# A change to a kernel

A Trainium2 kernel in Tile for eight cores. Each change is traced through the code before it is run; then its result is given, and at the end why.

## The inputs

From the reference program:

~~~python
kernel_name = 'mk_xattn_seq_d2_seqx_r4_f9a3ee'
~~~

The reference program's inputs, by name, type and shape, before any split over the cores:

~~~text
x: bfloat16 [128, 128, 256]
ctx_1024: bfloat16 [128, 128, 256]
mask_1x1xSxS2_fk1: bfloat16 [1, 1, 128, 128]
mask_Bx1x1xS2_fk0: bfloat16 [128, 1, 1, 128]
L0_xattn_mask: bfloat16 [256, 256]
L0_xattn_wq: bfloat16 [128, 16, 3]
L0_xattn_wk: bfloat16 [128, 16, 3]
L0_xattn_wv: bfloat16 [128, 16, 3]
L0_xattn_gamma: bfloat16 [128]
L0_xattn_beta: bfloat16 [128]
L1_xattn_mha1_wq: bfloat16 [256, 256]
L1_xattn_mha1_bq: bfloat16 [256]
L1_xattn_mha1_wk: bfloat16 [256, 256]
L1_xattn_mha1_bk: bfloat16 [256]
L1_xattn_mha1_wv: bfloat16 [256, 256]
L1_xattn_mha1_bv: bfloat16 [256]
L1_xattn_mha1_wo: bfloat16 [256, 256]
L1_xattn_mha1_bo: bfloat16 [256]
L1_xattn_mha2_wq: bfloat16 [256, 256]
L1_xattn_mha2_bq: bfloat16 [256]
L1_xattn_mha2_wk: bfloat16 [256, 256]
L1_xattn_mha2_bk: bfloat16 [256]
L1_xattn_mha2_wv: bfloat16 [256, 256]
L1_xattn_mha2_bv: bfloat16 [256]
L1_xattn_mha2_wo: bfloat16 [256, 256]
L1_xattn_mha2_bo: bfloat16 [256]
L1_xattn_ffn_w1: bfloat16 [256, 1024]
L1_xattn_ffn_b1: bfloat16 [1024]
L1_xattn_ffn_w2: bfloat16 [1024, 256]
L1_xattn_ffn_b2: bfloat16 [256]
L1_xattn_ln1_g: bfloat16 [256]
L1_xattn_ln1_b: bfloat16 [256]
L1_xattn_ln2_g: bfloat16 [256]
L1_xattn_ln2_b: bfloat16 [256]
L1_xattn_ln3_g: bfloat16 [256]
L1_xattn_ln3_b: bfloat16 [256]
~~~

## The kernel

This version passes the check below.

~~~python
from concourse import bass, mybir
from concourse.masks import make_identity
F32 = mybir.dt.float32
BF = mybir.dt.bfloat16
ACT = mybir.ActivationFunctionType
ALU = mybir.AluOpType
AX = mybir.AxisListType
NU = 8
LAG = 7
SHIFT2 = 30.0
SUM_LO, SUM_HI = 1e-30, 1e30
def input_shard_spec():
    ax = ("core_a", "core_b", "hbm")
    return {
        "x": (ax, None, None),
        "ctx_1024": (ax, None, None),
        "mask_Bx1x1xS2_fk0": (ax, None, None, None),
    }
class NS:
    pass
def bc(ap, n):
    return ap.unsqueeze(1).to_broadcast([128, n, ap.shape[1]])
def load_unit(tc, P, u, ins):
    nc = tc.nc
    ts = []
    for n, src in (("xp", "x"), ("cp", "ctx_1024")):
        t = P.io.tile([128, 2, 258], BF, name=n)
        nc.sync.dma_start(out=t[:, :, 1:257], in_=ins[src][bass.ds(2 * u, 2), :, :].rearrange("b c l -> c b l"))
        nc.gpsimd.tensor_copy(t[:, :, 0:258:257], t[:, :, 2:256:253])
        ts.append(t)
    return ts
def setup_a(tc, ins, P):
    nc = tc.nc
    W = NS()
    W.safe = False
    c = P.const
    W.ident = c.tile([128, 128], BF, name="ident")
    make_identity(nc, W.ident[:])
    wc = {}
    for n in ("wq", "wk", "wv"):
        wc[n] = c.tile([128, 16, 3], BF, name="w_c" + n)
        nc.scalar.dma_start(out=wc[n][:], in_=ins["L0_xattn_" + n][:, :, :])
    W.io0 = load_unit(tc, P, 0, ins)
    m0 = c.tile([128, 2, 256], BF, name="w_m0")
    nc.scalar.dma_start(out=m0[:], in_=ins["L0_xattn_mask"][:, :].rearrange("(t p) k -> p t k", p=128))
    W.g0 = c.tile([128, 128], BF, name="w_g0")
    nc.scalar.dma_start(out=W.g0[:], in_=ins["L0_xattn_gamma"][:].unsqueeze(0).to_broadcast([128, 128]))
    W.b0 = c.tile([128, 128], BF, name="w_b0")
    nc.scalar.dma_start(out=W.b0[:], in_=ins["L0_xattn_beta"][:].unsqueeze(0).to_broadcast([128, 128]))
    m8 = c.tile([128, 8], F32, name="m8")
    nc.gpsimd.memset(m8[:], 1.0)
    nc.gpsimd.affine_select(out=m8[:], in_=m8[:], pattern=[[-16, 8]], compare_op=ALU.is_ge, fill=0.0, base=0, channel_multiplier=1)
    nc.gpsimd.affine_select(out=m8[:], in_=m8[:], pattern=[[16, 8]], compare_op=ALU.is_ge, fill=0.0, base=15, channel_multiplier=-1)
    meo = c.tile([128, 2], F32, name="meo")
    nc.vector.tensor_reduce(out=meo[:], in_=m8[:].rearrange("p (g e) -> p e g", e=2), axis=AX.X, op=ALU.add)
    W.me, W.mo = meo[:, 0:1], meo[:, 1:2]
    for n in ("wq", "wk", "wv"):
        wt = c.tile([128, 3, 128], BF, name="ct" + n)
        ps = P.ps.tile([128, 3, 128], BF, name="ps_w", tag="a")
        for t in range(3):
            ex = P.tmp.tile([128, 8, 16], BF, name="ex")
            nc.vector.tensor_tensor(out=ex[:], in0=bc(wc[n][:, :, t], 8), in1=m8[:].unsqueeze(2).to_broadcast([128, 8, 16]), op=ALU.mult)
            nc.tensor.transpose(ps[:, t, :], ex[:].rearrange("p g i -> p (g i)"), W.ident[:])
        nc.vector.tensor_copy(wt[:], ps[:])
        setattr(W, "c" + n, wt)
    e0 = c.tile([128, 2, 256], BF, name="e0")
    nc.scalar.activation(e0[:], m0[:], ACT.Exp, scale=-1e9)
    W.ok = c.tile([128, 8], F32, name="okc")
    junk = P.tmp.tile([128, 128], BF, name="junk")
    nc.vector.tensor_scalar(junk[:], e0[:, 0, 128:256], 0.0, 0.0, op0=ALU.is_equal, op1=ALU.add, accum_out=W.ok[:, 0:1])
    nc.vector.tensor_scalar(junk[:], e0[:, 1, 0:128], 1.0, 0.0, op0=ALU.is_equal, op1=ALU.add, accum_out=W.ok[:, 1:2])
    ps = P.ps.tile([128, 2, 128], BF, name="ps_m", tag="a")
    for t in range(2):
        nc.tensor.transpose(ps[:, t, :], e0[:, t, t * 128:(t + 1) * 128], W.ident[:])
    W.e0d = c.tile([128, 2, 128], BF, name="e0d")
    nc.vector.tensor_copy(W.e0d[:], ps[:])
    W.eps = {}
    for e in (1e-5, 1e-6):
        W.eps[e] = c.tile([128, 1], F32, name="eps%d" % len(W.eps))
        nc.vector.memset(W.eps[e][:], e)
    W.va0 = [c.tile([128, 4, 8, 17], BF, name="va0_%d" % i) for i in range(3)]
    W.va1 = [c.tile([128, 2, 16, 17], BF, name="va1_%d" % i) for i in range(3)]
    W.va2 = [c.tile([128, 2, 16, 17], BF, name="va2_%d" % i) for i in range(3)]
    for v in W.va0 + W.va1 + W.va2:
        nc.gpsimd.memset(v[:], 1.0)
    return W
def setup_b(tc, ins, P, W):
    nc = tc.nc
    c = P.const
    def load(name, shape, ap, eng):
        t = c.tile(shape, BF, name="w_" + name)
        eng.dma_start(out=t[:], in_=ap)
        return t
    for k in ("mha1", "mha2"):
        for n in ("wk", "wq", "wv", "wo"):
            setattr(W, k + n, load(k + n, [128, 2, 256], ins["L1_xattn_%s_%s" % (k, n)][:, :].rearrange("(t p) f -> p t f", p=128), nc.scalar if k == "mha1" else nc.sync))
    rows = c.tile([28, 128], BF, name="vrows")
    names = ["mha1_bq", "mha1_bk", "mha1_bv", "mha2_bq", "mha2_bk", "mha2_bv", "ln1_g", "ln1_b", "ln2_g", "ln2_b"]
    r = 0
    W.col = {}
    for i, n in enumerate(names):
        nc.gpsimd.dma_start(out=rows[r:r + 2, :], in_=ins["L1_xattn_" + n][:].rearrange("(t p) -> t p", p=128))
        W.col[n] = r
        r += 2
    nc.gpsimd.dma_start(out=rows[r:r + 8, :], in_=ins["L1_xattn_ffn_b1"][:].rearrange("(t p) -> t p", p=128))
    W.col["ffn_b1"] = r
    m2 = load("m2", [16, 128], ins["mask_Bx1x1xS2_fk0"][:, 0, 0, :], nc.gpsimd)
    mb = load("mb", [128, 128], ins["mask_1x1xSxS2_fk1"][0, 0, 0:1, :].to_broadcast([128, 128]), nc.gpsimd)
    brow = c.tile([1, 3, 256], BF, name="brow")
    for i, n in enumerate(("mha1_bo", "mha2_bo", "ffn_b2")):
        nc.gpsimd.dma_start(out=brow[:, i, :], in_=ins["L1_xattn_" + n][:].unsqueeze(0))
    W.w1 = load("w1", [128, 2, 1024], ins["L1_xattn_ffn_w1"][:, :].rearrange("(t p) f -> p t f", p=128), nc.sync)
    W.w2 = load("w2", [128, 8, 256], ins["L1_xattn_ffn_w2"][:, :].rearrange("(t p) f -> p t f", p=128), nc.sync)
    W.g3 = load("g3", [128, 256], ins["L1_xattn_ln3_g"][:].unsqueeze(0).to_broadcast([128, 256]), nc.gpsimd)
    W.b3 = load("b3", [128, 256], ins["L1_xattn_ln3_b"][:].unsqueeze(0).to_broadcast([128, 256]), nc.gpsimd)
    ps = P.ps.tile([128, 28], BF, name="ps_v", tag="a")
    nc.tensor.transpose(ps[:], rows[:], W.ident[0:28, 0:28])
    W.cols = c.tile([128, 28], F32, name="cols")
    nc.vector.tensor_copy(W.cols[:], ps[:])
    colsb = c.tile([128, 28], BF, name="colsb")
    nc.vector.tensor_copy(colsb[:], W.cols[:])
    W.ones2 = c.tile([128, 128], BF, name="ones2")
    nc.vector.memset(W.ones2[:], 0.0)
    nc.vector.memset(W.ones2[0:1, :], 1.0)
    W.brows = c.tile([128, 3, 256], BF, name="brows")
    nc.vector.memset(W.brows[:], 0.0)
    for i, k in enumerate(("mha1", "mha2")):
        ps = P.ps.tile([1, 256], F32, name="ps_b", tag="a")
        cv = W.col[k + "_bv"]
        for t in range(2):
            nc.tensor.matmul(ps[:], colsb[:, cv + t:cv + t + 1], getattr(W, k + "wo")[:, t, :], start=(t == 0), stop=(t == 1))
        nc.vector.tensor_tensor(out=W.brows[0:1, i, :], in0=ps[:], in1=brow[:, i, :], op=ALU.add)
    nc.vector.tensor_copy(W.brows[0:1, 2, :], brow[:, 2, :])
    ps = P.ps.tile([128, 16], BF, name="ps_m2", tag="a")
    nc.tensor.transpose(ps[:], m2[:], W.ident[0:16, 0:16])
    W.m2c = c.tile([128, 16], F32, name="m2c")
    nc.vector.tensor_scalar(W.m2c[:], ps[:], -1e9, -SHIFT2, op0=ALU.mult, op1=ALU.add)
    mf = load("mf", [128, 128], ins["mask_1x1xSxS2_fk1"][0, 0, :, :], nc.gpsimd)
    junk = P.tmp.tile([128, 128], BF, name="junk")
    nc.vector.scalar_tensor_tensor(junk[:], mf[:], 1.0, mb[:], op0=ALU.mult, op1=ALU.is_equal, accum_out=W.ok[:, 2:3])
    W.mb = mb
    pieces = (-3992977408.0, -7012352.0, -10240.0)
    assert sum(pieces) == -4e9
    pid3 = c.tile([128, 4], F32, name="pid3")
    nc.gpsimd.iota(pid3[:], pattern=[[-32, 4]], base=0, channel_multiplier=1, allow_small_or_imprecise_dtypes=True)
    sel = c.tile([128, 3, 4], F32, name="sel")
    for i in range(3):
        nc.vector.tensor_scalar(sel[:, i, :], pid3[:], float(i), pieces[i], op0=ALU.is_equal, op1=ALU.mult)
    val = c.tile([128, 1], F32, name="val")
    nc.vector.tensor_reduce(out=val[:], in_=sel[:], axis=AX.XY, op=ALU.add)
    W.crow = c.tile([128, 512], BF, name="crow")
    nc.vector.memset(W.crow[:], 1.0)
    nc.vector.tensor_scalar(W.crow[:], W.crow[:], val[:], None, op0=ALU.mult)
    mm = c.tile([128, 1], F32, name="mm")
    nc.vector.tensor_reduce(out=mm[:], in_=mb[:], axis=AX.X, op=ALU.min)
    W.mmb = c.tile([128, 1], F32, name="mmb")
    nc.vector.tensor_scalar(W.mmb[:], mm[:], 1e9, None, op0=ALU.mult)
def rstd_of(nc, P, W, mv, n, eps):
    ln = P.st.tile([128, 4], F32, name="ln")
    nc.scalar.activation(ln[:, 0:n], mv[:, 0:n, 1], ACT.Ln, bias=W.eps[eps][:])
    rs = P.st.tile([128, 4], F32, name="rs")
    nc.scalar.activation(rs[:, 0:n], ln[:, 0:n], ACT.Exp, scale=-0.5)
    return rs
def masked_pair(nc, P, W, qf, shape, tag):
    qe = P.w.tile(shape, BF, name="qe" + tag)
    qo = P.w.tile(shape, BF, name="qo" + tag)
    nc.vector.tensor_scalar(qe[:], qf[:], W.me, None, op0=ALU.mult)
    nc.gpsimd.tensor_scalar(qo[:], qf[:], W.mo, 1.0, op0=ALU.mult, op1=ALU.mult)
    return qe, qo
def rc_of(P, W, u, o):
    if W.safe:
        return P.st.tile([128, 16], F32, name="src")[:]
    return P.rc[:, 96 * u + o:96 * u + o + 16]
def layer0(tc, P, W, u, ins):
    nc = tc.nc
    xp, cp = W.io0 if u is P.u0 else load_unit(tc, P, u, ins)
    psq = P.ps.tile([128, 2, 256], F32, name="psq", tag="a")
    for t in range(3):
        nc.tensor.matmul(psq[:], W.cwq[:, t, :], xp[:, :, t:t + 256], start=(t == 0), stop=(t == 2))
    qf = P.w.tile([128, 2, 256], BF, name="qf0")
    nc.scalar.copy(qf[:], psq[:])
    qe, qo = masked_pair(nc, P, W, qf, [128, 2, 256], "0")
    yield
    psk = P.ps.tile([128, 2, 256], F32, name="psk", tag="a")
    for t in range(3):
        nc.tensor.matmul(psk[:], W.cwk[:, t, :], cp[:, :, t:t + 256], start=(t == 0), stop=(t == 2))
    kf = P.w.tile([128, 2, 256], BF, name="kf0")
    nc.vector.tensor_copy(kf[:], psk[:])
    yield
    psv = P.ps.tile([128, 4, 128], F32, name="psv", tag="a")
    for b in range(2):
        for kt in range(2):
            for t in range(3):
                nc.tensor.matmul(psv[:, b * 2 + kt, :], cp[:, b, kt * 128 + t:kt * 128 + t + 128], W.cwv[:, t, :], start=(t == 0), stop=(t == 2))
    va = W.va0[0 if W.safe else u % 3]
    nc.scalar.copy(va[:, :, :, 0:16], psv[:].rearrange("p k (h d) -> p k h d", d=16))
    yield
    pt0, pt1 = {}, {}
    sc = float(8.0 ** -0.5)
    def scores0(b, half):
        s = P.ps2.tile([128, 2, 512], F32, name="s2", tag="s")
        for e, q in ((0, qe), (1, qo)):
            for gi in range(2):
                r = 32 * (2 * half + gi)
                nc.tensor.matmul(s[:, gi, e * 256:(e + 1) * 256], kf[r:r + 32, b, 0:128], q[r:r + 32, b, :], start=True, stop=True)
        p = P.pt.tile([128, 4, 256], BF, name="pt0")
        nc.scalar.activation(p[:].rearrange("p (g e) q -> p g (e q)", g=2), s[:], ACT.Exp, scale=sc)
        nc.gpsimd.tensor_tensor(out=p[:, :, 0:128], in0=p[:, :, 0:128], in1=bc(W.e0d[:, 0, :], 4), op=ALU.mult)
        pt0[b, half] = p
    def scores1(half):
        s = P.ps2.tile([128, 2, 512], F32, name="s2", tag="s")
        for b in range(2):
            for e, q in ((0, qe), (1, qo)):
                for gi in range(2):
                    r = 32 * (2 * half + gi)
                    o = (b * 2 + e) * 128
                    nc.tensor.matmul(s[:, gi, o:o + 128], kf[r:r + 32, b, 128:256], q[r:r + 32, b, 128:256], start=True, stop=True)
        p = P.pt.tile([128, 8, 128], BF, name="pt1")
        nc.scalar.activation(p[:].rearrange("p (g e) q -> p g (e q)", g=2), s[:], ACT.Exp, scale=sc)
        nc.gpsimd.tensor_tensor(out=p[:], in0=p[:], in1=bc(W.e0d[:, 1, :], 8), op=ALU.mult)
        pt1[half] = p
    for args in () if W.safe else ((0,), (1,), (0, 0), (0, 1), (1, 0), (1, 1)):
        (scores1 if len(args) == 1 else scores0)(*args)
        yield
    psc = P.ps.tile([128, 4, 128], BF, name="psc", tag="a")
    for b in range(2):
        for t in range(2):
            nc.tensor.transpose(psc[:, b * 2 + t, :], cp[:, b, 1 + t * 128:129 + t * 128], W.ident[:])
    cT = P.l.tile([128, 4, 128], BF, name="cT")
    nc.vector.tensor_copy(cT[:], psc[:])
    yield
    xr = P.w.tile([128, 4, 128], F32, name="xr")
    mv = P.st.tile([128, 4, 2], F32, name="mv")
    bs = P.st.tile([128, 4, 6], F32, name="bs")
    for b in range(2):
        po = P.ps.tile([128, 16, 17], F32, name="po", tag="a")
        for qt in range(2):
            for h in range(8):
                if W.safe:
                    r, q = 32 * (h // 2), (qe, qo)[h % 2]
                    pT = safe_head(nc, P, W, q[r:r + 32, b, qt * 128:(qt + 1) * 128], kf[r:r + 32, b, :], W.M0[:, qt, :], sc)
                    for kt in range(2):
                        nc.tensor.matmul(po[:, qt * 8 + h, :], pT[:, kt, :], va[:, b * 2 + kt, h, :], start=(kt == 0), stop=(kt == 1))
                    continue
                half, ge = h // 4, h % 4
                nc.tensor.matmul(po[:, qt * 8 + h, :], pt0[b, half][:, ge, qt * 128:(qt + 1) * 128], va[:, b * 2, h, :], start=True, stop=(qt == 0))
                if qt == 1:
                    nc.tensor.matmul(po[:, qt * 8 + h, :], pt1[half][:, (ge // 2) * 4 + b * 2 + ge % 2, :], va[:, b * 2 + 1, h, :], start=False, stop=True)
        psx = P.ps.tile([128, 2, 128], BF, name="psx", tag="a")
        for qt in range(2):
            nc.tensor.transpose(psx[:, qt, :], xp[:, b, 1 + qt * 128:129 + qt * 128], W.ident[:])
        rc = rc_of(P, W, u, 16 * b)
        nc.vector.reciprocal(rc, po[:, :, 16])
        on = P.w.tile([128, 16, 16], F32, name="on0")
        nc.vector.tensor_tensor(out=on[:], in0=po[:, :, 0:16], in1=rc.unsqueeze(2).to_broadcast([128, 16, 16]), op=ALU.mult)
        nc.vector.tensor_tensor(out=xr[:, 2 * b:2 * b + 2, :], in0=psx[:], in1=on[:].rearrange("p (t h) d -> p t (h d)", t=2), op=ALU.add)
        yield
        for qt in range(2):
            nc.vector.bn_stats(out=bs[:, 2 * b + qt, :], in_=xr[:, 2 * b + qt, :])
        for qt in range(2):
            nc.vector.bn_aggr(out=mv[:, 2 * b + qt, :], in_=bs[:, 2 * b + qt, :])
    yield
    rs = rstd_of(nc, P, W, mv, 4, 1e-5)
    yield
    z = P.w.tile([128, 4, 128], BF, name="z0")
    for i in range(4):
        nc.vector.tensor_scalar(z[:, i, :], xr[:, i, :], mv[:, i, 0:1], rs[:, i:i + 1], op0=ALU.subtract, op1=ALU.mult)
    x1 = P.l.tile([128, 4, 128], BF, name="x1")
    nc.vector.tensor_tensor(out=x1[:], in0=z[:], in1=bc(W.g0[:], 4), op=ALU.mult)
    nc.vector.tensor_tensor(out=x1[:], in0=x1[:], in1=bc(W.b0[:], 4), op=ALU.add)
    return x1, cT
def mha(tc, P, W, u, k, xq, xkv):
    nc = tc.nc
    first = k == "mha1"
    wq, wk, wv, wo = (getattr(W, k + n) for n in ("wq", "wk", "wv", "wo"))
    xq4 = xq[:].rearrange("p (b t) c -> p b t c", b=2)
    xk4 = xkv[:].rearrange("p (b t) c -> p b t c", b=2)
    def proj(w, x4, bias, name):
        ps = P.ps.tile([128, 2, 2, 128], F32, name="psp", tag="a")
        for t in range(2):
            for dt in range(2):
                nc.tensor.matmul(ps[:, t, :, :], w[:, dt, t * 128:(t + 1) * 128], x4[:, :, dt, :], start=(dt == 0), stop=(dt == 1))
        o = P.w.tile([128, 2, 2, 128], BF, name=name)
        cb = W.col[k + bias]
        nc.vector.tensor_tensor(out=o[:].rearrange("p t b c -> p t (b c)"), in0=ps[:].rearrange("p t b c -> p t (b c)"),
                                in1=W.cols[:, cb:cb + 2].unsqueeze(2).to_broadcast([128, 2, 256]), op=ALU.add)
        return o
    qf = proj(wq, xq4, "_bq", "qf" + k)
    yield
    kf = proj(wk, xk4, "_bk", "kf" + k)
    qe, qo = masked_pair(nc, P, W, qf, [128, 2, 2, 128], k)
    yield
    psv = P.ps.tile([128, 2, 256], F32, name="psv1", tag="a")
    for b in range(2):
        for dt in range(2):
            nc.tensor.matmul(psv[:, b, :], xk4[:, b, dt, :], wv[:, dt, :], start=(dt == 0), stop=(dt == 1))
    if first:
        va = W.va1[0 if W.safe else u % 3]
        nc.scalar.copy(va[:, :, :, 0:16], psv[:].rearrange("p b (h d) -> p b h d", d=16))
    else:
        va = W.va2[0 if W.safe else u % 3]
        nc.scalar.copy(va[:, :, :, 0:16], psv[:].rearrange("p b (h d) -> p b h d", d=16))
    yield
    ats = []
    for b in range(2):
        pts = []
        for half in () if W.safe else range(2):
            s = P.ps2.tile([128, 2, 512], F32, name="s2", tag="s")
            if first:
                for gi in range(2):
                    r = 32 * (2 * half + gi)
                    nc.tensor.matmul(s[:, gi, :], W.mb[r:r + 3, :], W.crow[r:r + 3, :], start=True, stop=False)
            for t in range(2):
                for e, q in ((0, qe), (1, qo)):
                    for gi in range(2):
                        r = 32 * (2 * half + gi)
                        o = (t * 2 + e) * 128
                        nc.tensor.matmul(s[:, gi, o:o + 128], kf[r:r + 32, t, b, :], q[r:r + 32, t, b, :], start=not first, stop=(not first or (t == 1 and e == 1)))
            p = P.pt.tile([128, 2, 4, 128], BF, name="ptm")
            bias = W.mmb[:] if first else W.m2c[:, 2 * u + b:2 * u + b + 1]
            nc.scalar.activation(p[:].rearrange("p g e q -> p g (e q)"), s[:], ACT.Exp, scale=0.25, bias=bias)
            pts.append(p)
            yield
        po = P.ps.tile([128, 16, 17], F32, name="po1", tag="a")
        for h in range(16):
            t, g, e = h // 8, (h % 8) // 2, h % 2
            if W.safe:
                r, q = 32 * g, (qe, qo)[e]
                pT = safe_head(nc, P, W, q[r:r + 32, t, b, :], kf[r:r + 32, t, b, :], (W.M1 if first else W.M2[b])[:], 0.25)
                nc.tensor.matmul(po[:, h, :], pT[:, 0, :], va[:, b, h, :], start=True, stop=True)
                continue
            nc.tensor.matmul(po[:, h, :], pts[g // 2][:, g % 2, t * 2 + e, :], va[:, b, h, :], start=True, stop=True)
        rc = rc_of(P, W, u, (32 if first else 64) + 16 * b)
        nc.vector.reciprocal(rc, po[:, :, 16])
        at = P.w.tile([128, 16, 16], BF, name="at" + k)
        nc.vector.tensor_tensor(out=at[:], in0=po[:, :, 0:16], in1=rc.unsqueeze(2).to_broadcast([128, 16, 16]), op=ALU.mult)
        ats.append(at)
    yield
    psT = P.ps.tile([128, 4, 128], BF, name="psT", tag="a")
    for b in range(2):
        for t in range(2):
            nc.tensor.transpose(psT[:, b * 2 + t, :], ats[b][:, 8 * t:8 * t + 8, :].rearrange("p h d -> p (h d)"), W.ident[:])
    aT = P.w.tile([128, 4, 128], BF, name="aT" + k)
    nc.vector.tensor_copy(aT[:], psT[:])
    yield
    psy = P.ps.tile([128, 2, 256], F32, name="psy", tag="a")
    for b in range(2):
        nc.tensor.matmul(psy[:, b, :], W.ones2[:], W.brows[:, 0 if first else 1, :], start=True, stop=False)
        for t in range(2):
            nc.tensor.matmul(psy[:, b, t * 128:(t + 1) * 128], xq[:, b * 2 + t, :], W.ident[:], start=False, stop=False)
        for t in range(2):
            nc.tensor.matmul(psy[:, b, :], aT[:, b * 2 + t, :], wo[:, t, :], start=False, stop=(t == 1))
    z = yield from norm(tc, P, W, psy, "1" if first else "2")
    yield
    name = "ln1" if first else "ln2"
    psz = P.ps.tile([128, 2, 2, 128], BF, name="psz", tag="a")
    for b in range(2):
        for t in range(2):
            nc.tensor.transpose(psz[:, b, t, :], z[:, b, t * 128:(t + 1) * 128], W.ident[:])
    o = P.l.tile([128, 4, 128], BF, name="o" + name)
    o4 = o[:].rearrange("p (b t) c -> p b t c", b=2)
    cg, cb = W.col[name + "_g"], W.col[name + "_b"]
    for t in range(2):
        nc.vector.tensor_scalar(o4[:, :, t, :], psz[:, :, t, :], W.cols[:, cg + t:cg + t + 1], W.cols[:, cb + t:cb + t + 1], op0=ALU.mult, op1=ALU.add)
    return o
def norm(tc, P, W, psy, tag):
    nc = tc.nc
    ys = P.w.tile([128, 2, 256], F32, name="ys")
    nc.scalar.copy(ys[:], psy[:])
    yield
    bs = P.st.tile([128, 4, 6], F32, name="bs")
    mv = P.st.tile([128, 4, 2], F32, name="mv")
    for b in range(2):
        nc.vector.bn_stats(out=bs[:, b, :], in_=ys[:, b, :])
    for b in range(2):
        nc.vector.bn_aggr(out=mv[:, b, :], in_=bs[:, b, :])
    yield
    rs = rstd_of(nc, P, W, mv, 2, 1e-6)
    yield
    z = P.w.tile([128, 2, 256], BF, name="z" + tag)
    for b in range(2):
        nc.vector.tensor_scalar(z[:, b, :], ys[:, b, :], mv[:, b, 0:1], rs[:, b:b + 1], op0=ALU.subtract, op1=ALU.mult)
    return z
def ffn(tc, P, W, u, x2):
    nc = tc.nc
    x4 = x2[:].rearrange("p (b t) c -> p b t c", b=2)
    hT = P.w.tile([128, 8, 2, 128], BF, name="hT")
    cb = W.col["ffn_b1"]
    for mp in range(4):
        ps = P.ps.tile([128, 2, 2, 128], F32, name="psh", tag="a")
        for i in range(2):
            m = 2 * mp + i
            for dt in range(2):
                nc.tensor.matmul(ps[:, i, :, :], W.w1[:, dt, m * 128:(m + 1) * 128], x4[:, :, dt, :], start=(dt == 0), stop=(dt == 1))
        for i in range(2):
            m = 2 * mp + i
            if mp % 2 == 0:
                nc.scalar.activation(hT[:, m, :, :], ps[:, i, :, :], ACT.Relu, bias=W.cols[:, cb + m:cb + m + 1])
            else:
                nc.vector.tensor_scalar(hT[:, m, :, :], ps[:, i, :, :], W.cols[:, cb + m:cb + m + 1], 0.0, op0=ALU.add, op1=ALU.max)
        yield
    psy = P.ps.tile([128, 2, 256], F32, name="psy", tag="a")
    for b in range(2):
        nc.tensor.matmul(psy[:, b, :], W.ones2[:], W.brows[:, 2, :], start=True, stop=False)
        for t in range(2):
            nc.tensor.matmul(psy[:, b, t * 128:(t + 1) * 128], x2[:, b * 2 + t, :], W.ident[:], start=False, stop=False)
        for m in range(8):
            nc.tensor.matmul(psy[:, b, :], hT[:, m, b, :], W.w2[:, m, :], start=False, stop=(m == 7))
    z = yield from norm(tc, P, W, psy, "3")
    yield
    o = P.w.tile([128, 2, 256], BF, name="ofin")
    nc.gpsimd.tensor_tensor(out=o[:], in0=z[:], in1=bc(W.g3[:], 2), op=ALU.mult)
    nc.gpsimd.tensor_tensor(out=o[:], in0=o[:], in1=bc(W.b3[:], 2), op=ALU.add)
    return o
def send(tc, P, u, o, out):
    nc = tc.nc
    every = P.ev.tile([128, 8, 2, 256], BF, name="every")
    with tc.collective(replica_groups=[list(range(8))], shared_outs=[every[:]], sems=1) as cc:
        (recv,) = cc.sems
        inc = cc.remote_dma_broadcast_einops(every[:].rearrange("p r b l -> p r (b l)"), o.rearrange("p b l -> p (b l)"), remote_sem=recv, repeat="R p f -> S p R f")
        cc.wait_inc(recv, inc, acquire=[every[:]])
    dst = out[:, :, :].rearrange("(r n) c l -> n c r l", r=8)
    for b in range(2):
        nc.sync.dma_start(out=dst[2 * u + b], in_=every[:, :, b, :])
def verdict(tc, P, W):
    nc = tc.nc
    n = 96 * NU
    junk = P.tmp.tile([128, n], F32, name="junkr")
    nc.vector.tensor_scalar(junk[:], P.rc[:], 1.0 / SUM_HI, 0.0, op0=ALU.is_ge, op1=ALU.add, accum_out=W.ok[:, 3:4])
    nc.vector.tensor_scalar(junk[:], P.rc[:], 1.0 / SUM_LO, 0.0, op0=ALU.is_le, op1=ALU.add, accum_out=W.ok[:, 4:5])
    tot = P.st.tile([128, 1], F32, name="tot")
    nc.vector.tensor_reduce(out=tot[:], in_=W.ok[:, 0:5], axis=AX.X, op=ALU.add)
    good = P.const.tile([128, 2], BF, name="good")
    nc.vector.tensor_scalar(good[:], tot[:].to_broadcast([128, 2]), float(2 * n + 3 * 128), None, op0=ALU.is_equal)
    goods = P.const.tile([128, 8, 2], BF, name="goods")
    with tc.collective(replica_groups=[list(range(8))], shared_outs=[goods[:]], sems=1) as cc:
        (recv,) = cc.sems
        inc = cc.remote_dma_broadcast_einops(goods[:], good[:], remote_sem=recv, repeat="R p f -> S p R f")
        cc.wait_inc(recv, inc, acquire=[goods[:]])
    ones = P.const.tile([128, 1], BF, name="onec")
    nc.vector.memset(ones[:], 1.0)
    ps = P.ps.tile([1, 8], F32, name="ps_g", tag="a")
    nc.tensor.matmul(ps[:], ones[:], goods[:, :, 0], start=True, stop=True)
    sm = P.st.tile([1, 1], F32, name="sm")
    nc.vector.tensor_reduce(out=sm[:], in_=ps[:], axis=AX.X, op=ALU.add)
    cnt = P.const.tile([1, 1], mybir.dt.int32, name="cnt")
    nc.vector.tensor_copy(cnt[:], sm[:])
    return cnt
def safe_head(nc, P, W, q, k, mask, scale):
    n = k.shape[1]
    s = P.ps.tile([128, n], F32, name="ss", tag="s")
    nc.tensor.matmul(s[:], q, k, start=True, stop=True)
    lg = P.w.tile([128, n], F32, name="lg")
    nc.vector.scalar_tensor_tensor(lg[:], s[:], scale, mask, op0=ALU.mult, op1=ALU.add)
    mx = P.st.tile([128, 1], F32, name="mx")
    nc.vector.tensor_reduce(out=mx[:], in_=lg[:], axis=AX.X, op=ALU.max)
    nc.vector.tensor_scalar(lg[:], lg[:], mx[:], None, op0=ALU.subtract)
    p = P.w.tile([128, n], BF, name="sp")
    nc.scalar.activation(p[:], lg[:], ACT.Exp)
    pT = P.ps.tile([128, n // 128, 128], BF, name="spT", tag="t")
    for t in range(n // 128):
        nc.tensor.transpose(pT[:, t, :], p[:, t * 128:(t + 1) * 128], W.ident[:])
    o = P.w.tile([128, n // 128, 128], BF, name="pTs")
    nc.vector.tensor_copy(o[:], pT[:])
    return o
def safe_pass(tc, P, W, ins, out):
    nc = tc.nc
    W.safe = True
    W.M0 = P.const.tile([128, 2, 256], F32, name="M0")
    W.M1 = P.const.tile([128, 128], F32, name="M1")
    t0 = P.w.tile([128, 2, 256], BF, name="t0")
    nc.sync.dma_start(out=t0[:], in_=ins["L0_xattn_mask"][:, :].rearrange("(t p) k -> p t k", p=128))
    nc.vector.tensor_scalar(W.M0[:], t0[:], -1e9, None, op0=ALU.mult)
    t1 = P.w.tile([128, 128], BF, name="t1")
    nc.sync.dma_start(out=t1[:], in_=ins["mask_1x1xSxS2_fk1"][0, 0, :, :])
    nc.vector.tensor_scalar(W.M1[:], t1[:], -1e9, None, op0=ALU.mult)
    res = P.const.tile([128, 2 * NU, 256], BF, name="res")
    with tc.For_i(0, NU, 1) as i:
        W.M2 = []
        for b in range(2):
            t2 = P.w.tile([128, 128], BF, name="t2")
            nc.sync.dma_start(out=t2[:], in_=ins["mask_Bx1x1xS2_fk0"][bass.ds(2 * i + b, 1), 0, 0, :].to_broadcast([128, 128]))
            m = P.w.tile([128, 128], F32, name="M2")
            nc.vector.tensor_scalar(m[:], t2[:], -1e9, None, op0=ALU.mult)
            W.M2.append(m)
        g = body(tc, P, W, i, ins)
        try:
            while True:
                next(g)
        except StopIteration as e:
            nc.vector.tensor_copy(res[:, bass.ds(2 * i, 2), :], e.value[:])
    for u in range(NU):
        send(tc, P, u, res[:, 2 * u:2 * u + 2, :], out)
def unit(tc, P, W, u, ins, out):
    o = yield from body(tc, P, W, u, ins)
    if u == NU - 1:
        P.cnt = verdict(tc, P, W)
    yield
    send(tc, P, u, o[:], out)
def body(tc, P, W, u, ins):
    x1, cT = yield from layer0(tc, P, W, u, ins)
    yield
    o1 = yield from mha(tc, P, W, u, "mha1", x1, x1)
    yield
    o2 = yield from mha(tc, P, W, u, "mha2", o1, cT)
    yield
    return (yield from ffn(tc, P, W, u, o2))
def run(gens, lag, at_step):
    live, step = [], 0
    gens = list(gens)
    while gens or live:
        if step in at_step:
            at_step[step]()
        if gens and step % lag == 0:
            live.append(gens.pop(0))
        for g in list(live):
            try:
                next(g)
            except StopIteration:
                live.remove(g)
        step += 1
def kernel(tc, ins, outs):
    nc = tc.nc
    P = NS()
    with tc.sbuf_pool(name="const", bufs=1) as P.const:
        with (
            tc.sbuf_pool(name="tmp", bufs=2) as P.tmp,
            tc.sbuf_pool(name="io", bufs=4) as P.io,
            tc.sbuf_pool(name="w", bufs=2) as P.w,
            tc.sbuf_pool(name="l", bufs=4) as P.l,
            tc.sbuf_pool(name="st", bufs=12) as P.st,
            tc.sbuf_pool(name="pt", bufs=6) as P.pt,
            tc.sbuf_pool(name="ev", bufs=3) as P.ev,
            tc.psum_pool(name="ps", bufs=4) as P.ps,
            tc.psum_pool(name="ps2", bufs=2) as P.ps2,
        ):
            P.rc = P.const.tile([128, 96 * NU], F32, name="rcs")
            nc.scalar.preload_act_table_set("natural_log_exp_and_others")
            P.u0 = 0
            W = setup_a(tc, ins, P)
            gens = [unit(tc, P, W, u, ins, outs[0]) for u in range(NU)]
            run(gens, LAG, {4: lambda: setup_b(tc, ins, P, W)})
        good = nc.values_load(P.cnt[:], min_val=0, max_val=1024)
        with tc.If(good < 1024):
            with (
                tc.sbuf_pool(name="s_const", bufs=1) as P.const,
                tc.sbuf_pool(name="s_io", bufs=1) as P.io,
                tc.sbuf_pool(name="s_w", bufs=1) as P.w,
                tc.sbuf_pool(name="s_l", bufs=2) as P.l,
                tc.sbuf_pool(name="s_st", bufs=4) as P.st,
                tc.sbuf_pool(name="s_ev", bufs=2) as P.ev,
                tc.psum_pool(name="s_ps", bufs=2) as P.ps,
            ):
                P.u0 = None
                safe_pass(tc, P, W, ins, outs[0])
~~~

## The check

Each version is built for the chip and then run in the instruction-level simulator with its race detector on. The run must end, and the outputs must be finite and agree with the reference within bounds. A version can fail by a data race, a semaphore race, a deadlock, NaN or inf, wrong values, a read of memory that it has not written, or a refusal by the build. The simulator fills memory that was never written with NaN and refuses most reads of bytes that still belong to an earlier tile. Tile gives a tile its slot at its first write; tiles of one tag take their slots in the order in which the code first writes them, while other ready work may be reordered; a deadlock over slots is found when the kernel is built.

## Change 1, to the kernel above

~~~diff
--- before.py
+++ after.py
@@ -6,7 +6,7 @@
 ALU = mybir.AluOpType
 AX = mybir.AxisListType
 NU = 8
-LAG = 7
+LAG = 3
 SHIFT2 = 30.0
 SUM_LO, SUM_HI = 1e-30, 1e30
 def input_shard_spec():
~~~

### Trace

1. The diff has one hunk: `LAG = 7` becomes `LAG = 3`. `run` uses it in `step % lag == 0`, so unit u makes its first trip at step 3u instead of 7u. No shape, index or semaphore line changes. What changes is the interleaving of code order, and with it the order or the spacing of first writes in the tags that the units share (`ps` tag "a" with 4 slots, `ps2` tag "s" with 2, the `w`, `l`, `pt`, `io`, `st` and `ev` tags) and the sharing of `va0`, `va1`, `va2` by `u % 3`.

2. Segments of one unit, counted from the yields, starting at 0.
   - `layer0`: 0 q, 1 k, 2 v into `va0`, 3 to 8 scores, 9 `psc` and `cT`, 10 first `po`, 11 second `po`, 12 statistics, 13 `rstd_of`, 14 `x1`.
   - `mha1`: 15 q, 16 k, 17 v, 18 to 21 scores, with the first `po1` in 20, 22 second `po1`, 23 `aT`, 24 `psy`, 25, 26, 27 `z`, 28 `psz`.
   - `mha2`: 29 q, 30 k, 31 v, and so on to 42.
   - `ffn`: 43 to 51. `send` is 52.

   All eight units are live from step 21.

3. Does the sharing of `va0` by `u % 3` now overwrite values too early? Unit 0 writes `va0[0]` at step 2 and reads it at steps 10 and 11. Unit 3 starts at step 9 and writes `va0[0]` at step 11. The loop `for g in list(live)` runs unit 0 before unit 3, so the last read precedes the write in code order by a few lines. Units 4 and 7 have the same offsets. `va1` is written in segment 17 and last read in 22, five segments against nine. `va2` matches it. No value is lost here.

4. Can `qe0`, `qo0` and `kf0` (pool `w`, 2 slots) block? They live from segments 0 and 1 to segment 8. Unit 2 wants slots at steps 6 and 7, while unit 0 reads until step 8. Unit 2's `psk` (tag "a") is held until `kf` can be written. Unit 0's scores at steps 7 and 8 need tag "s" and `pt0`, not tag "a". Unit 2's first scores come at step 9, behind unit 0's last. This wait ends, since other ready work may go ahead.

5. `pt0` has 6 slots and takes 4 per unit. Unit 0 fills steps 5 to 8, unit 1 steps 8 to 11. Unit 1's third tile, at step 10, needs unit 0's first `po` group of step 10, which precedes it in code. `pt1` has 6 slots, two per unit: unit 3 at step 12 needs unit 0's release at step 11. Both advance.

6. `cT = P.l.tile(...)` has 4 slots in pool `l`. It is written in segment 9 and read in `mha2` through `xk4 = xkv[:]...`: by the k projection in segment 30 and by `nc.tensor.matmul(psv[:, b, :], xk4[:, b, dt, :], wv[:, dt, :], ...)` in segment 31. It therefore lives 22 segments. At lag 3 the fifth `cT`, unit 4's, comes at step 12 + 9 = 21, and its slot is free only after unit 0's segment 31 at step 31.

7. What does the blocked `cT` write hold? `psc` is tag "a" and already written by the transposes. Its only reader is `nc.vector.tensor_copy(cT[:], psc[:])`, so `psc` keeps a bank until the copy runs. In code order the `psc` first writes are:
   - unit 4: step 21
   - unit 5: step 24
   - unit 6: step 27
   - unit 7: step 21 + 9 = 30

   Every `cT` slot belongs to units 0 to 3, and the first release among them is unit 0's, at step 31. None of these four `psc` tiles can be released before it.

8. Does unit 0's reader escape? At step 30 unit 0 runs first, so its k projection `psp` precedes unit 7's `psc` and can use the remaining slot. At step 31 unit 0 needs `psv = P.ps.tile([128, 2, 256], F32, name="psv1", tag="a")`, whose first write follows unit 7's `psc` in tag order. The pool is `tc.psum_pool(name="ps", bufs=4)`, so the four held `psc` tiles take all of it. `psv1` waits for a `psc`; the `psc` of unit 4 waits for a `cT` slot; unit 0's `cT` waits for the `psv1` matmuls. The cycle is closed, and reordering of other work cannot open it, because first writes within one tag keep code order.

9. At the old lag unit 4 reaches `psc` at step 28 + 9 = 37, after unit 0's step 31, so that cycle had no start. At lag 3 the margin is missed by one step at unit 7, which is enough.

10. Remaining places: `x1` lives segments 14 to 24 in 4 slots, against a reuse distance of 12, and closes. Pool sizes do not change, so no space question arises. `send` keeps its unit order.

11. Weighing: values survive the interleaving, as traced for the `va` tiles. The slot cycle over tag "a" and `cT` is certain on any schedule that keeps tag order, and it is met when the kernel is built. The forecast is a deadlock over slots.

Verdict before the run: it deadlocks (chance of passing: 4 in 100).

### Result

The version deadlocked.

~~~text
concourse.bass_interp.DeadlockException: Deadlock detected!
Tile cT_1378 (needed by I-1379, InstTensorCopy from kernel.py::230) is waiting for a slot of tag 'cT' (without tag= or offset=, a tile's tag is its name) of pool 'l' (bufs=4); all of that tag's slots are held by cT_1096, cT_506, cT_680, cT_873.
Tile psv1_2294 (needed by I-2295, InstMatmult from kernel.py::296) is waiting for a slot of tag 'a' of pool 'ps' (bufs=4); all of that tag's slots are held by psc_1373, psc_1695, psc_1994, psc_2287.
Tile ptm_2518 (needed by I-2519, InstActivation from kernel.py::321) is waiting for a slot of tag 'ptm' (without tag= or offset=, a tile's tag is its name) of pool 'pt' (bufs=6); all of that tag's slots are held by ptm_2163, ptm_2261, ptm_2274, ptm_2345, ptm_2406, ptm_2457.
Tile s2_2560 (needed by I-2561, InstMatmult from kernel.py::312) is waiting for a slot of tag 's' of pool 'ps2' (bufs=2); all of that tag's slots are held by s2_2509, s2_2547.
If the tiles on a line above must be live at the same time, raise bufs= for their tag or give some of them another tag.
Core 0, ins I-1701, InstTensorCopy from kernel.py::230 deadlocked waiting for instruction I-1379, InstTensorCopy from kernel.py::230 to start in instruction I-1701
Core 0, ins I-2000, InstTensorCopy from kernel.py::230 deadlocked waiting for instruction I-1701, InstTensorCopy from kernel.py::230 to start in instruction I-2000
Core 0, ins I-2296, InstMatmult from kernel.py::296 deadlocked waiting for instruction I-2295, InstMatmult from kernel.py::296 to start in instruction I-2296
Core 0, ins I-2297, InstMatmult from kernel.py::296 deadlocked waiting for instruction I-2296, InstMatmult from kernel.py::296 to start in instruction I-2297
Core 0, ins I-2299, InstTensorCopy from kernel.py::302 deadlocked waiting for instruction I-2298, InstMatmult from kernel.py::296 to complete in instruction I-2299
[cut]
~~~

## Trying a fix

Steps 6 to 8 found it: cT_1378 is unit 4's, psv1_2294 is unit 0's, and psc_1373, psc_1695, psc_1994 and psc_2287 belong to units 4 to 7. `LAG = 3` needs eight live `cT` slots; giving only `cT` eight avoids quadrupling the growth across pool `l`.

~~~diff
--- before.py
+++ after.py
@@ -227,5 +227,5 @@
         for t in range(2):
             nc.tensor.transpose(psc[:, b * 2 + t, :], cp[:, b, 1 + t * 128:129 + t * 128], W.ident[:])
-    cT = P.l.tile([128, 4, 128], BF, name="cT")
+    cT = P.ct.tile([128, 4, 128], BF, name="cT")
     nc.vector.tensor_copy(cT[:], psc[:])
     yield
@@ -529,4 +529,5 @@
             tc.sbuf_pool(name="w", bufs=2) as P.w,
             tc.sbuf_pool(name="l", bufs=4) as P.l,
+            tc.sbuf_pool(name="ct", bufs=8) as P.ct,
             tc.sbuf_pool(name="st", bufs=12) as P.st,
             tc.sbuf_pool(name="pt", bufs=6) as P.pt,
@@ -548,4 +549,5 @@
                 tc.sbuf_pool(name="s_w", bufs=1) as P.w,
                 tc.sbuf_pool(name="s_l", bufs=2) as P.l,
+                tc.sbuf_pool(name="s_ct", bufs=2) as P.ct,
                 tc.sbuf_pool(name="s_st", bufs=4) as P.st,
                 tc.sbuf_pool(name="s_ev", bufs=2) as P.ev,
~~~

Eight units write eight `cT` tiles, so none waits and every `psc` is released. Four more slots of 1 KiB bring the main pools to roughly 198 KiB per partition, below 208. A hidden shortage remains at step 47: unit 0 wants `ys` while units 2 and 7 hold both slots. Their releases need only `st` and `z` tiles, no bank of tag "a", so that wait ends. Likely passes. Chance of passing: 88 in 100.

The patched version passed the check.

The run confirms that the four-slot limit on `cT` was the fault and that the forecast's `ys` wait ends; the patched version was not run on a chip. The patch cures the fault and keeps `LAG = 3`, giving up 4 KiB per partition. "`LAG = 3` needs eight live `cT` slots" is too strong: eight tiles are live in code order, but by count five slots leave three `psc` tiles waiting and one bank free. No run tested five.

## Why change 1 failed

The deciding rule is the one stated with the check: first writes within a tag keep code order. Unit 0's `psv1` therefore cannot be written before unit 7's `psc`, which takes the fourth bank of tag "a", even though the matmuls on `psv1` would free a `cT` slot. At `LAG = 7` unit 4 reaches `psc` at step 37, after unit 0's last read of `cT` at step 31, so no `psc` had to wait for a `cT` slot.

On a chip. The build stops while the instructions are being ordered, so no program exists and nothing reaches a chip.

The trace in hindsight. Step 8 decided it, on the counts of steps 6 and 7. The deciding steps 6, 7 and 8 hold. The first result settles the doubt whether reordering could open the cycle: it did not. The patched version passes at `LAG = 3`, which bears out step 3 on the values and step 4 on the wait for `qe0`, `qo0` and `kf0`. Step 10 leaves out two waits: at step 47 unit 0 wants a `ys` slot while units 2 and 7 hold both, and unit 3, next in that tag, must wait for unit 7's slot, released at step 48. Both waits end, because the holders are released without a new bank of tag "a".

To carry over. When the lag between software-pipelined units is shortened, compare each tile's lifetime in steps with slots times lag if a unit writes the tag once, and list the first writes in code order if it writes the tag more often, as with `ys`; where a tile must wait, count how many PSUM tiles the blocked writes hold in a shared tag before the releasing reader asks that tag for a slot.
